# A change to a kernel

A Trainium2 kernel in Tile for eight cores. Each change is traced through the code before it is run; then its result is given, and at the end why.

## The inputs

From the reference program:

~~~python
kernel_name = 'mk_xattn_ffn_d1_seqx_r4_84ec20'
~~~

The reference program's inputs, by name, type and shape, before any split over the cores:

~~~text
x: bfloat16 [32, 112, 512]
ctx_2048: bfloat16 [32, 375, 512]
mask_BxSxS2_ff0: bfloat16 [32, 112, 375]
L0_xattn_wq: bfloat16 [512, 512]
L0_xattn_bq: bfloat16 [512]
L0_xattn_wk: bfloat16 [512, 512]
L0_xattn_bk: bfloat16 [512]
L0_xattn_wv: bfloat16 [512, 512]
L0_xattn_bv: bfloat16 [512]
L0_xattn_wo: bfloat16 [512, 512]
L0_xattn_bo: bfloat16 [512]
L0_ffn_gate_up_proj: bfloat16 [8, 704, 512]
L0_ffn_down_proj: bfloat16 [8, 512, 352]
L0_ffn_router_w: bfloat16 [8, 512]
~~~

## The kernel

This version passes the check below. Parts that the changes do not touch are left out, as marked.

~~~python
import contextlib
import numpy as np
from concourse import mybir
import concourse.bass as bass
from concourse.masks import make_identity
from concourse.libnrt import logical_to_physical_core_id, get_dma_mask_from_physical, PhysicalAddress
BF = mybir.dt.bfloat16
F16 = mybir.dt.float16
F32 = mybir.dt.float32
I32 = mybir.dt.int32
AF = mybir.ActivationFunctionType
OP = mybir.AluOpType
AX = mybir.AxisListType
ET = mybir.EngineType
NB, N, C, L, H, D = 4, 112, 512, 375, 16, 32
E, HID = 8, 352
LP = 384
LC = [128, 128, 119]
MAGIC = 1536.0
ISD = float(np.float32(1.0 / np.sqrt(D)))
SHIFT = 36.0
SUM_LO, SUM_HI = 1e-26, 1e35
MASK_HI, MASK_LO, MASK_OFF = 4.0, -80.0, -1000.0
FORCE_SLOW = False
def input_shard_spec():
    A = ("core_a", "core_b", "hbm")
    return {"x": (A, None, None), "ctx_2048": (A, None, None), "mask_BxSxS2_ff0": (A, None, None)}
def kernel(tc, ins, outs):
# ... lines 29 to 31 left out
    W = {k: ins["L0_xattn_" + k] for k in ("wq", "wk", "wv", "wo", "bq", "bk", "bv", "bo")}
    gup, dp, rw = ins["L0_ffn_gate_up_proj"], ins["L0_ffn_down_proj"], ins["L0_ffn_router_w"]
    outr = out.rearrange("(r b) n c -> r b n c", b=NB)
    pieces = [(0, 2), (2, 3), (3, 4)]
    gath = [nc.dram_tensor(f"gath{b0}", [8, b1 - b0, N, C], BF) for b0, b1 in pieces]
    with contextlib.ExitStack() as st:
        cst = st.enter_context(tc.sbuf_pool(name="cst", bufs=1))
        psM = st.enter_context(tc.psum_pool(name="psM", bufs=2))
        psT = st.enter_context(tc.psum_pool(name="psT", bufs=2))
        sb = st.enter_context(tc.sbuf_pool(name="att", bufs=1))
        gT = cst.tile([128, E, 4, 2 * HID], BF, name="gT")
        dT = cst.tile([128, E, 3, C], BF, name="dT")
        x1 = cst.tile([N, NB, C], F32, name="x1")
        hT = cst.tile([128, 4, NB * N], BF, name="hT")
        cwT = cst.tile([E, NB * N], BF, name="cwT")
        identb = cst.tile([128, 128], BF, name="identb")
        identh = cst.tile([128, 128], F16, name="identh")
        identf = cst.tile([128, 128], F32, name="identf")
        onesf = cst.tile([128, 128], F32, name="onesf")
        sp = contextlib.ExitStack()
        pr = sp.enter_context(tc.sbuf_pool(name="prep", bufs=1))
        xn = sb.tile([N, NB, C], BF, name="xn")
        ofa = sb.tile([128, NB * C], F32, name="ofa")
        wo_n = ofa[:, :2 * C].bitcast(BF).rearrange("p (j c) -> p j c", j=4)
        wo_q = ofa[:, 2 * C:].bitcast(F16).rearrange("p (j c) -> p j c", j=4)
        wn = {"wq": pr.tile([128, 4, C], BF, name="n_wq"), "wo": wo_n}
        wT = {k: sb.tile([128, 4, C], BF, name="T_" + k) for k in ("wk", "wv", "wo")}
        wT["wq"] = pr.tile([128, 4, C], BF, name="T_wq")
        cTs = sb.tile([128, NB, 4, LP], BF, name="cT")
        cT = [cTs[:, b] for b in range(NB)]
        cO = [0, 0, 0, LP - L]
        ctxf = ctx.rearrange("b l c -> (b l) c")
        mk = sb.tile([N, NB, LP], BF, name="mk")
        pb = pr.tile([128, 2, 4], BF, name="pb")
        bvb = sb.tile([128, C], BF, name="bvb")
        bob = sb.tile([128, C], BF, name="bob")
        rwn = sb.tile([E, C], BF, name="rwn")
        nc.gpsimd.memset(mk[:, :, L:], 0.0)
        make_identity(nc, identb[:])
        nc.sync.dma_start(out=xn[:], in_=x.rearrange("b n c -> n b c"))
        nc.scalar.dma_start(out=wn["wq"][:], in_=W["wq"].rearrange("(j p) c -> p j c", p=128))
        def load_ctx(b):
            nc.sync.dma_start_transpose(out=cT[b], in_=ctxf[b * L - cO[b]:b * L - cO[b] + LP])
        nc.sync.dma_start_transpose(out=wT["wk"][:], in_=W["wk"][:, :])
        load_ctx(0)
        nc.sync.dma_start_transpose(out=wT["wv"][:], in_=W["wv"][:, :])
        load_ctx(1)
        nc.sync.dma_start(out=wn["wo"], in_=W["wo"].rearrange("(j p) c -> p j c", p=128))
        nc.sync.dma_start(out=mk[:, :, :L], in_=mask.rearrange("b n l -> n b l"))
        load_ctx(2)
        load_ctx(3)
        for e in range(E):
            nc.sync.dma_start_transpose(out=gT[:, e], in_=gup[e])
            nc.sync.dma_start_transpose(out=dT[:, e, 0:2], in_=dp[e, :, 0:256])
            nc.sync.dma_start_transpose(out=dT[:, e, 2:3], in_=dp[e, :, 224:352])
        nc.gpsimd.dma_start(out=pb[:, 0], in_=W["bq"].rearrange("(j p) -> p j", p=128))
        nc.gpsimd.dma_start(out=pb[:, 1], in_=W["bk"].rearrange("(j p) -> p j", p=128))
        nc.gpsimd.dma_start(out=rwn[:], in_=rw[:, :])
        nc.gpsimd.dma_start(out=bob[:], in_=W["bo"][:].partition_broadcast(128))
        nc.gpsimd.dma_start(out=bvb[:], in_=W["bv"][:].partition_broadcast(128))
        nc.vector.tensor_copy(out=identh[:], in_=identb[:])
        nc.vector.tensor_copy(out=identf[:], in_=identb[:])
        nc.gpsimd.memset(onesf[:], 1.0)
        consts = cst.tile([128, 4], F32, name="consts")
        nc.gpsimd.memset(consts[:, 0:1], -SHIFT)
        nc.gpsimd.memset(consts[:, 1:2], -MAGIC)
        nc.gpsimd.memset(consts[:, 2:3], float(np.e))
        nc.gpsimd.memset(consts[:, 3:4], MAGIC)
        mhalf = cst.tile([128, 4], F32, name="mhalf")
        nc.gpsimd.memset(mhalf[:], -0.5)
        okone = cst.tile([128, 1], BF, name="okone")
        nc.gpsimd.memset(okone[:], 1.0)
        iot = cst.tile([128, E], F32, name="iot")
        for e in range(E):
            nc.gpsimd.memset(iot[:, e:e + 1], float(e))
        kT = sb.tile([128, NB, 4, LP], BF, name="kT")
        V = sb.tile([128, 3, NB * H, D + 1], BF, name="V")
        qT = sb.tile([128, NB, 4, N], BF, name="qT")
# ... lines 110 to 113 left out
        rsum = sb.tile([N, NB, H], F32, name="rsum")
        def quant_scales(pool, am, rows, ncol, tag):
            s = pool.tile([128, ncol], F32, name="s_" + tag)
            inv = pool.tile([128, ncol], F32, name="i_" + tag)
            nc.vector.tensor_scalar(out=s[:rows], in0=am, scalar1=1.0 / 127.0, scalar2=1e-8, op0=OP.mult, op1=OP.max)
            nc.vector.reciprocal(out=inv[:rows], in_=s[:rows])
            return s, inv
        T = dict(PE=0.0, ACT=0.0, DVE=0.0, POOL=0.0)
        R = {}
        taken = dict(mm=0, tr=0, S=0, gu=0)
        depth = dict(mm=2, tr=2, S=2, gu=3)
        streams = []
        HOP = 0.2
        def slot(kind):
            return f"{kind}.{taken[kind] % depth[kind]}"
        def take(kind):
            t = slot(kind)
            taken[kind] += 1
            R.pop(t, None)
            return t
        def use(eng, us, *made):
            T[eng] += us
            for t in made:
                R[t] = T[eng] + HOP
        def reset():
            top = max(T.values())
            for e in T:
                T[e] = top
            for kind in depth:
                for i in range(depth[kind]):
                    R[f"{kind}.{i}"] = 0.0
        def begins(want):
            eng, deps = want
            t = T[eng]
            for d in deps:
                d = d() if callable(d) else slot(d) if d in depth else d
                if d not in R:
                    return None
                t = max(t, R[d])
            return t
        def step(stream):
            eng, t = stream[1][0], begins(stream[1])
            T[eng] = t
            stream[1] = next(stream[2], None)
            if stream[1] is None:
                streams.remove(stream)
        def start(pri, task):
            want = next(task, None)
            if want is not None:
                streams.append([pri, want, task])
                streams.sort(key=lambda x: x[0])
        def run_all():
            while streams:
                able = [(begins(x[1]), x) for x in streams]
                able = [x for x in able if x[0] is not None]
                first = min(x[0] for x in able)
                step(next(x for t, x in able if t <= first + 0.25))
        def tick():
            again = True
            while again:
                again = False
                for x in list(streams):
                    t = begins(x[1])
                    if t is not None and t <= T["PE"] + 0.15:
                        step(x)
                        again = True
        def mm_tile():
            return psM.tile([128, C], F32, name="mm")
        def fold_max(src, rows, op1, op2, dst, tag):
            f1 = pr.tile([128, 4, 256], BF, name="f1")
            f2 = pr.tile([128, 4, 128], BF, name="f2")
            nc.vector.tensor_tensor(out=f1[:rows], in0=src[:rows, :, :256], in1=src[:rows, :, 256:], op=op1)
            nc.vector.tensor_tensor(out=f2[:rows], in0=f1[:rows, :, :128], in1=f1[:rows, :, 128:], op=op2)
            nc.vector.tensor_reduce(out=dst, in_=f2[:rows], axis=AX.X, op=op2)
        sw, inv_w, qh_w = {}, {}, {}
        def w_absmax(k):
            f = pr.tile([128, 4, C], BF, name="wf")
            nc.scalar.activation(out=f[:], in_=wn[k][:], func=AF.Abs)
            return f
        def w_scales(k, f):
            am = sb.tile([128, 4], F32, name="am_" + k)
            fold_max(f, 128, OP.max, OP.max, am[:], k)
            sw[k], inv_w[k] = quant_scales(sb, am[:], 128, 4, k)
        def w_quant(k, js, on_act=True):
            if k not in qh_w:
                qh_w[k] = pr.tile([128, 4, C], F16, name="qh")
            for j in js:
                if on_act:
                    nc.scalar.activation(out=qh_w[k][:, j], in_=wn[k][:, j], func=AF.Identity, bias=consts[:, 3:4], scale=inv_w[k][:, j:j + 1])
                else:
                    nc.vector.tensor_scalar(out=qh_w[k][:, j], in0=wn[k][:, j], scalar1=inv_w[k][:, j:j + 1], scalar2=MAGIC, op0=OP.mult, op1=OP.add)
        def w_transpose(k, ch):
            t = psT.tile([128, 2, C], F16, name="tr")
            for cj in range(2):
                for oj in range(4):
                    nc.tensor.transpose(t[:, cj, oj * 128:(oj + 1) * 128], qh_w[k][:, oj, (2 * ch + cj) * 128:(2 * ch + cj + 1) * 128], identh[:])
            nc.scalar.activation(out=wT[k][:, 2 * ch:2 * ch + 2], in_=t[:], func=AF.Identity, bias=consts[:, 1:2])
        def projK(b, o):
            p, t = mm_tile(), f"k{b}.{o}"
            free = take("mm")
            for k in range(4):
                nc.tensor.matmul(p[:, :L], lhsT=wT["wk"][:, k, o * 128:(o + 1) * 128], rhs=cT[b][:, k, cO[b]:cO[b] + L], start=(k == 0), stop=(k == 3))
            use("PE", 0.77, t)
            eng = "DVE" if b and T["DVE"] + 0.3 < T["ACT"] else "ACT"
            yield eng, [t]
            if eng == "DVE":
                nc.vector.tensor_scalar(out=kT[:, b, o, :L], in0=p[:, :L], scalar1=biasf[:, 1, o:o + 1], scalar2=None, op0=OP.add)
            else:
                nc.scalar.activation(out=kT[:, b, o, :L], in_=p[:, :L], func=AF.Identity, bias=biasf[:, 1, o:o + 1])
            use(eng, 0.5, free, f"K{b}.{o}")
        def projV(b, k):
            p, t = mm_tile(), f"v{b}.{k}"
            free = take("mm")
            for kk in range(4):
                nc.tensor.matmul(p[:LC[k]], lhsT=cT[b][:, kk, cO[b] + k * 128:cO[b] + k * 128 + LC[k]], rhs=wT["wv"][:, kk], start=(kk == 0), stop=(kk == 3))
            pv3 = p[:LC[k]].rearrange("p (h d) -> p h d", d=D)
            use("PE", 1.05, t)
            eng = "DVE" if T["DVE"] < T["ACT"] else "ACT"
            yield eng, [t]
            Vo = V[:LC[k], k, b * H:(b + 1) * H, :D]
            if eng == "DVE":
                nc.vector.tensor_copy(out=Vo, in_=pv3)
            else:
                nc.scalar.copy(out=Vo, in_=pv3)
            use(eng, 0.57, free, f"V{b}.{k}")
        ms = contextlib.ExitStack()
        ms.enter_context(tc.manual_schedule(engines={ET.PE, ET.Activation, ET.DVE, ET.Pool, ET.SP}))
        biasf = sb.tile([128, 2, 4], F32, name="biasf")
        nc.gpsimd.tensor_scalar(out=biasf[:, 1], in0=pb[:, 1], scalar1=1.0, scalar2=None, op0=OP.mult)
        nc.gpsimd.tensor_scalar(out=biasf[:, 0], in0=pb[:, 0], scalar1=ISD, scalar2=None, op0=OP.mult)
        wf = w_absmax("wq")
        st6 = pr.tile([N, NB, 6], F32, name="st6")
        mv = sb.tile([N, NB, 2], F32, name="mv")
        for b in range(NB):
            nc.vector.bn_stats(out=st6[:, b], in_=xn[:, b])
        for b in range(NB):
            nc.vector.bn_aggr(out=mv[:, b], in_=st6[:, b])
        rstd = pr.tile([N, NB], F32, name="rstd")
        nc.vector.tensor_scalar(out=rstd[:], in0=mv[:, :, 1], scalar1=1e-5, scalar2=None, op0=OP.add)
        nc.gpsimd.tensor_tensor(out=rstd[:], in0=rstd[:], in1=mhalf[:N], op=OP.pow)
        w_scales("wq", wf)
        mx = pr.tile([N, 2, NB], F32, name="mx")
        fold_max(xn, N, OP.max, OP.max, mx[:, 0], "a")
        fold_max(xn, N, OP.min, OP.min, mx[:, 1], "b")
        a2 = pr.tile([N, 2, NB], F32, name="a2")
        nc.vector.tensor_tensor(out=a2[:, 0], in0=mx[:, 0], in1=mv[:, :, 0], op=OP.subtract)
        nc.vector.tensor_tensor(out=a2[:, 1], in0=mv[:, :, 0], in1=mx[:, 1], op=OP.subtract)
        aa = pr.tile([N, NB], F32, name="aa")
        nc.vector.tensor_tensor(out=aa[:], in0=a2[:, 0], in1=a2[:, 1], op=OP.max)
        nc.vector.tensor_tensor(out=aa[:], in0=aa[:], in1=rstd[:], op=OP.mult)
        sx, ivx = quant_scales(sb, aa[:], N, NB, "x")
        nc.vector.tensor_tensor(out=ivx[:N], in0=ivx[:N], in1=rstd[:], op=OP.mult)
        qb = pr.tile([N, NB], F32, name="qb")
        nc.vector.tensor_tensor(out=qb[:], in0=ivx[:N], in1=mv[:, :, 0], op=OP.mult)
        nc.vector.tensor_scalar(out=qb[:], in0=qb[:], scalar1=-1.0, scalar2=MAGIC, op0=OP.mult, op1=OP.add)
        qx = pr.tile([N, NB, C], F16, name="qx")
        for b in range(NB):
            nc.vector.tensor_scalar(out=qx[:, b], in0=xn[:, b], scalar1=ivx[:N, b:b + 1], scalar2=qb[:, b:b + 1], op0=OP.mult, op1=OP.add)
        dg = pr.tile([N, NB, N], F32, name="dg")
        for b in range(NB):
            nc.gpsimd.tensor_scalar(out=dg[:, b], in0=identf[:N, :N], scalar1=sx[:N, b:b + 1], scalar2=ISD, op0=OP.mult, op1=OP.mult)
        w_quant("wq", (0, 1))
        list(projK(0, 0))
        list(projK(0, 1))
        w_quant("wq", (2, 3))
        list(projK(0, 2))
        list(projK(0, 3))
        w_transpose("wq", 0)
        w_transpose("wq", 1)
        xT = pr.tile([128, 4, NB * N], BF, name="xT")
        for half in range(2):
            t = psT.tile([128, 2, C], F16, name="tr")
            for jj in range(2):
                for b in range(NB):
                    nc.tensor.transpose(t[:, jj, b * N:(b + 1) * N], qx[:, b, (2 * half + jj) * 128:(2 * half + jj + 1) * 128], identh[:N, :N])
            if half == 0:
                nc.vector.tensor_scalar(out=xT[:, 0:2], in0=t[:, :, :NB * N], scalar1=-MAGIC, scalar2=None, op0=OP.add)
            else:
                nc.scalar.activation(out=xT[:, 2:4], in_=t[:, :, :NB * N], func=AF.Identity, bias=consts[:, 1:2])
        sxp = mm_tile()
        nc.tensor.matmul(sxp[:, :NB * N], lhsT=onesf[:N], rhs=dg[:].rearrange("p b n -> p (b n)"), start=True, stop=True)
        sxb = pr.tile([128, NB * N], F32, name="sxb")
        nc.vector.tensor_copy(out=sxb[:], in_=sxp[:, :NB * N])
        for o in range(4):
            p = mm_tile()
            for k in range(4):
                nc.tensor.matmul(p[:, :NB * N], lhsT=wT["wq"][:, k, o * 128:(o + 1) * 128], rhs=xT[:, k], start=(k == 0), stop=(k == 3))
            qf = pr.tile([128, NB * N], F32, name="qf", bufs=2)
            nc.vector.scalar_tensor_tensor(out=qf[:], in0=p[:, :NB * N], scalar=sw["wq"][:, o:o + 1], in1=sxb[:], op0=OP.mult, op1=OP.mult)
            nc.scalar.activation(out=qT[:, :, o], in_=qf[:].rearrange("p (b n) -> p b n", n=N), func=AF.Identity, bias=biasf[:, 0, o:o + 1])
        rwT = sb.tile([128, 4, E], BF, name="rwT")
        rwp = psT.tile([128, 2, C], BF, name="tr")
        for j in range(4):
            nc.tensor.transpose(rwp[:, 0, j * E:(j + 1) * E], rwn[:, j * 128:(j + 1) * 128], identb[:E, :E])
        nc.vector.tensor_copy(out=rwT[:], in_=rwp[:, 0, :4 * E].rearrange("p (j e) -> p j e", e=E))
        sp.close()
        wk3 = st.enter_context(tc.sbuf_pool(name="wk3", bufs=2, reuse_waits="tile"))
        swo = sb.tile([128, C], F32, name="swo")
        def prep_wo():
            am = sb.tile([128, 4], F32, name="am_wo")
            yield "DVE", ["wo"]
            for j in range(4):
                nc.vector.tensor_reduce(out=am[:, j:j + 1], in_=wn["wo"][:, j], axis=AX.X, op=OP.max, apply_absolute_value=True)
                use("DVE", 0.6)
                yield "DVE", []
            s, inv = quant_scales(sb, am[:], 128, 4, "wo")
            use("DVE", 0.5)
            for j in range(4):
                nc.vector.tensor_scalar(out=wo_q[:, j], in0=wn["wo"][:, j], scalar1=inv[:, j:j + 1], scalar2=MAGIC, op0=OP.mult, op1=OP.add)
            use("DVE", 0.9, "wo_q")
            dgo = wk3.tile([128, C], F32, name="yf", bufs=1)
            yield "POOL", ["wo_q"]
            for j in range(4):
                nc.gpsimd.tensor_scalar(out=dgo[:, j * 128:(j + 1) * 128], in0=identf[:], scalar1=s[:, j:j + 1], scalar2=None, op0=OP.mult)
            use("POOL", 2.3, "dgo")
            for ch in range(2):
                yield "PE", ["wo_q", "tr"]
                free = take("tr")
                t = psT.tile([128, 2, C], F16, name="tr")
                for cj in range(2):
# ... lines 334 to 351 left out
        def small(n, cols, dt=F32):
            return wk3.tile([N, cols], dt, name=n)
        def post(b, slow=False):
# ... lines 355 to 363 left out
            qo = wk3.tile([N, C], F16, name="qo")
# ... lines 365 to 368 left out
            t = psT.tile([128, 2, C], F16, name="tr")
# ... lines 370 to 374 left out
            oT = wk3.tile([128, 4, N], BF, name="oT")
# ... lines 376 to 387 left out
            yf = wk3.tile([128, C], F32, name="yf", bufs=1)
# ... lines 389 to 404 left out
            hb = wk3.tile([N, C], BF, name="hb")
# ... lines 406 to 409 left out
            t = psT.tile([128, 2, C], BF, name="tr")
# ... lines 411 to 445 left out
            t = psT.tile([128, 2, C], BF, name="tr")
# ... lines 447 to 451 left out
        def normalise(O, nh, sums, dst):
            rc = wk3.tile([N, 8], F32, name="rc")
            nc.vector.tensor_copy(out=sums, in_=O[:N, :, D])
            nc.vector.reciprocal(out=rc[:, :nh], in_=sums)
            nc.vector.tensor_tensor(out=dst.rearrange("p (h d) -> p h d", d=D), in0=O[:N, :, :D], in1=rc[:, :nh].unsqueeze(2).to_broadcast([N, nh, D]), op=OP.mult)
        def slow_attn(b, sl):
            with tc.For_i(0, 4) as g:
                qs = sl.tile([128, N], BF, name="qs")
                nc.vector.tensor_copy(out=qs[:], in_=qT[:, bass.ds(b, 1), bass.ds(g, 1), :])
                ks = sl.tile([128, LP], BF, name="ks")
                nc.vector.tensor_copy(out=ks[:], in_=kT[:, bass.ds(b, 1), bass.ds(g, 1), :])
                for j in range(4):
                    S = mm_tile()
                    nc.tensor.matmul(S[:N, :L], lhsT=qs[32 * j:32 * j + 32, :], rhs=ks[32 * j:32 * j + 32, :L], start=True, stop=True, tile_position=(32 * j, 0))
                    sm = sl.tile([N, L], F32, name="sm")
# ... lines 467 to 470 left out
                    pn = sl.tile([N, L], BF, name="pn")
                    nc.scalar.activation(out=pn[:], in_=sm[:], func=AF.Exp, bias=nm[:])
                    t = psT.tile([128, 2, C], BF, name="tr")
                    for k in range(3):
                        nc.tensor.transpose(t[:LC[k], 0, k * N:(k + 1) * N], pn[:, k * 128:k * 128 + LC[k]], identb[:N, :N])
                    pT = sl.tile([128, 3, N], BF, name="pT")
                    for k in range(3):
                        nc.vector.tensor_copy(out=pT[:LC[k], k], in_=t[:LC[k], 0, k * N:(k + 1) * N])
                    O = mm_tile()
# ... lines 480 to 484 left out
                    nc.vector.tensor_tensor(out=o, in0=o, in1=bvb[:N, bass.ds((g * 4 + j) * D, D)], op=OP.add)
        fb = st.enter_context(tc.sbuf_pool(name="ffn", bufs=2, reuse_waits="tile"))
        HO = [0, 128, 224]
        CH = 3 * E
        NP = CH // 2
        at = [fb.tile([128, CH, 128], BF, name="at0", bufs=1)[:], cTs[:, 2:4].rearrange("p b j l -> p (b j l)").rearrange("p (c n) -> p c n", n=128)]
        okv = at[0].rearrange("p c n -> p (c n)")
        okm = okv[:N, :NB * LP].rearrange("p (b l) -> p b l", b=NB)
        okt = okv[:N, NB * LP:(NB + 2) * LP].rearrange("p (b l) -> p b l", b=2)
        outt = wT["wk"][:N]
        cbs, Ys, hs = {}, {}, {}
        def weights(b, e):
            yield "PE", [f"cwT{b}", "mm"]
            free = take("mm")
            cp = mm_tile()
            for i in range(4):
                nc.tensor.matmul(cp[:, i * N:(i + 1) * N], lhsT=identb[:E, e + i:e + i + 1].to_broadcast([E, 128]), rhs=cwT[:, b * N:b * N + N], start=True, stop=True)
            use("PE", 0.23, f"cp{b}.{e}")
            yield "ACT", [f"cp{b}.{e}"]
            cb = fb.tile([128, 4 * N], BF, name="cb", bufs=4)
            nc.scalar.copy(out=cb[:], in_=cp[:, :4 * N])
            use("ACT", 0.43, free, f"cb{b}.{e}")
            for i in range(4):
                yield "DVE", [f"cb{b}.{e}"] + ([f"used{b - 1}.{e + i - 2}"] if b and e + i > 1 else [])
                h = fb.tile([128, 4, N], BF, name="hs", bufs=10)
                nc.vector.tensor_tensor(out=h[:], in0=hT[:, :, b * N:b * N + N], in1=cb[:, i * N:(i + 1) * N].unsqueeze(1).to_broadcast([128, 4, N]), op=OP.mult)
                hs[b, e + i] = h
                use("DVE", 0.3, f"hs{b}.{e + i}")
        last_exp = []
        late_psum = []
        def gu_kind():
            return slot("gu" if late_psum else "mm")
        def gate_up(b, i):
            es = sorted({2 * i // 3, (2 * i + 1) // 3})
            yield "PE", [gu_kind, f"hT{b}"] + (["at0"] if b == 0 else []) + [f"hs{b}.{e}" for e in es]
            if late_psum:
                free = take("gu")
                gu = late_psum[0].tile([128, 4 * 128], F32, name="gu", bufs=3)
            else:
                free = take("mm")
                gu = mm_tile()
            gu = gu[:].rearrange("p (s n) -> p s n", s=4)
            for s in range(4):
                e, j = divmod(2 * i + s % 2, 3)
                o = s // 2 * HID + HO[j]
                for k in range(4):
                    rhs = hs[b, e][:, k] if s > 1 else hT[:, k, b * N:b * N + N]
                    nc.tensor.matmul(gu[:, s, :N], lhsT=gT[:, e, k, o:o + 128], rhs=rhs, start=(k == 0), stop=(k == 3))
                use("PE", 0.23, f"gu{b}.{i}.{s}")
                if s == 1:
                    yield "PE", []
            for c in (2 * i, 2 * i + 1):
                if c % 3 == 2:
                    R[f"used{b}.{c // 3}"] = T["PE"]
            start(0, act(b, i, gu, free))
        def act(b, i, gu, free):
            yield "ACT", [f"gu{b}.{i}.1"]
            sg = fb.tile([128, 2, N], BF, name="sg", bufs=4)
            a = at[b % 2][:, 2 * i:2 * i + 2, :N]
            th = None
            if last_exp:
                nc.scalar.activation(out=sg[:], in_=gu[:, 0:2, :N], func=AF.Silu)
            else:
                th = fb.tile([128, 2, N], F32, name="th", bufs=1)
# ... lines 549 to 560 left out
        def slow_gate_up(e, sl):
# ... lines 562 to 565 left out
            cb = sl.tile([128, N], BF, name="scb")
            nc.scalar.copy(out=cb[:], in_=cp[:, :N])
            hse = sl.tile([128, 4, N], BF, name="shs")
            nc.vector.tensor_tensor(out=hse[:], in0=hT[:, :, :N], in1=cb[:].unsqueeze(1).to_broadcast([128, 4, N]), op=OP.mult)
            for j in range(3):
# ... lines 571 to 574 left out
                sg = sl.tile([128, N], BF, name="ssg")
                nc.scalar.activation(out=sg[:], in_=gu[:, :N], func=AF.Silu)
                nc.vector.tensor_tensor(out=at[0][:, bass.ds(e * 3 + j, 1), :N], in0=gu[:, 256:256 + N], in1=sg[:], op=OP.mult)
        def down(b, c):
            e, i = divmod(c, 3)
            if c == 0:
                Ys[b] = late_psum[0].tile([128, C], F32, name="Y", bufs=1)
            nc.tensor.matmul(Ys[b][:], lhsT=at[b % 2][:, c], rhs=dT[:, e, i], start=(c == 0), stop=(c == CH - 1))
            use("PE", 0.26)
            if c == CH - 1:
                nc.vector.tensor_tensor(out=outt[:, b], in0=Ys[b][:N], in1=x1[:, b], op=OP.add)
# ... lines 586 to 634 left out
        flags = sb.tile([1, 1], I32, name="flags")
        tmk = sb.tile([1, 1], F32, name="tmk")
        def check():
            yield "DVE", [f"of{b}.{h}" for b in range(NB) for h in range(2)]
            ok = wk3.tile([N, 2, NB, H], F32, name="ok", bufs=1)
# ... lines 640 to 648 left out
            tot = wk3.tile([1, 1], F32, name="tot", bufs=1)
            nc.vector.tensor_reduce(out=tot[:], in_=p[:1, :2 * NB * H], axis=AX.X, op=OP.add)
            good = float(N * NB * (LP + 2 * H))
            nc.vector.tensor_scalar(out=flags[:], in0=tot[:], scalar1=tmk[:], scalar2=good + (1.0 if FORCE_SLOW else 0.0), op0=OP.add, op1=OP.is_lt)
            use("DVE", 0.6, free)
        spP = contextlib.ExitStack()
        pp = spP.enter_context(tc.sbuf_pool(name="pp", bufs=1, reuse_waits="tile"))
        spS = contextlib.ExitStack()
        psS = spS.enter_context(tc.psum_pool(name="psS", bufs=2))
        Pt = [pp.tile([128, 3, H * N + 16], BF, name=f"P{i}") for i in range(2)]
        for i in range(2):
            nc.gpsimd.memset(Pt[i][:, :, H * N:], 0.0)
        ets, Ss = {}, {}
        def exp_mask(b, mt, free):
            yield "ACT", [f"mt{b}"]
            ets[b] = pp.tile([128, 3, N], BF, name="et", bufs=2)
            nc.scalar.activation(out=ets[b][:], in_=mt[:, 0, :3 * N].rearrange("p (k n) -> p k n", n=N), func=AF.Exp)
            use("ACT", 0.34, free, f"et{b}")
        def scores():
            for b in range(NB):
                yield "PE", ["tr", "mk"] + ([f"mul{b - 2}.{k}" for k in range(3)] if b > 1 else [])
                free = take("tr")
                mt = psT.tile([128, 2, C], BF, name="tr")
                for k in range(3):
                    nc.tensor.transpose(mt[:, 0, k * N:(k + 1) * N], mk[:, b, k * 128:(k + 1) * 128], identb[:N, :N])
                use("PE", 0.17, f"mt{b}")
                start(0, exp_mask(b, mt, free))
                for k in range(3):
                    for jh in range(2):
                        yield "PE", ["S", "qT"] + [f"K{b}.{o}" for o in range(4)]
                        free = take("S")
                        S = psS.tile([128, 2, C], F32, name="S")
                        for g in range(4):
                            for j in (2 * jh, 2 * jh + 1):
                                nc.tensor.matmul(S[:, j % 2, g * N:(g + 1) * N], lhsT=kT[32 * j:32 * j + 32, b, g, k * 128:(k + 1) * 128],
                                                 rhs=qT[32 * j:32 * j + 32, b, g], start=True, stop=True, tile_position=(32 * j, 0))
                        Ss[b, k, jh] = S, free
                        use("PE", 0.3, f"S{b}.{k}.{jh}")
        def exps():
            for b in range(NB):
                for k in range(3):
                    for jh in range(2):
                        yield "ACT", [f"S{b}.{k}.{jh}"] + ([f"pv{b - 2}.0", f"pv{b - 2}.1"] if b > 1 else [])
                        S, free = Ss[b, k, jh]
                        Pv = Pt[b % 2][:, k, :H * N].rearrange("p (g j n) -> p j g n", j=4, n=N)
                        nc.scalar.activation(out=Pv[:, 2 * jh:2 * jh + 2], in_=S[:, :, :4 * N].rearrange("p j (g n) -> p j g n", n=N), func=AF.Exp, bias=consts[:, 0:1])
                        use("ACT", 0.89, free, f"P{b}.{k}.{jh}")
            last_exp.append(True)
            spS.close()
            late_psum.append(st.enter_context(tc.psum_pool(name="psF", bufs=2)))
        def mask_mult(ks, eng, step, us):
            for b in range(NB):
                for k in ks:
                    for h in range(0, H, step):
                        yield eng, [f"P{b}.{k}.0", f"P{b}.{k}.1", f"et{b}"]
                        pk = Pt[b % 2][:LC[k], k, h * N:(h + step) * N].rearrange("p (h n) -> p h n", n=N)
                        (nc.gpsimd if eng == "POOL" else nc.vector).tensor_tensor(out=pk, in0=pk, in1=ets[b][:LC[k], k:k + 1, :].to_broadcast([LC[k], step, N]), op=OP.mult)
                        use(eng, us, *([f"mul{b}.{k}"] if h + step == H else []))
        def norm(b, hh, O, free):
            yield "DVE", [f"pv{b}.{hh}"]
            normalise(O[:, :8 * (D + 1)].rearrange("p (h d) -> p h d", d=D + 1), 8, rsum[:, b, hh * 8:hh * 8 + 8], ofa[:N, b * C + hh * 256:b * C + (hh + 1) * 256])
            use("DVE", 0.75, free, f"on{b}.{hh}")
            yield "POOL", [f"on{b}.{hh}"]
            o = ofa[:N, b * C + hh * 256:b * C + (hh + 1) * 256]
            nc.gpsimd.tensor_tensor(out=o, in0=o, in1=bvb[:N, hh * 256:(hh + 1) * 256], op=OP.add)
            use("POOL", 0.57, f"of{b}.{hh}")
        def pv():
            for b in range(NB):
                P = Pt[b % 2]
                for hh in range(2):
                    yield "PE", ["mm"] + [f"mul{b}.{k}" for k in range(3)] + [f"V{b}.{k}" for k in range(3)] + ["wo_q" if b < 2 else "wo_done"]
                    free = take("mm")
                    O = mm_tile()
                    for h8 in range(8):
                        h = hh * 8 + h8
                        for k in range(3):
                            nc.tensor.matmul(O[:, h8 * (D + 1):(h8 + 1) * (D + 1)], lhsT=P[:LC[k], k, h * N:h * N + 128], rhs=V[:LC[k], k, b * H + h], start=(k == 0), stop=(k == 2))
                    use("PE", 0.66, f"pv{b}.{hh}")
                    start(0, norm(b, hh, O, free))
        def project():
            for v in range(NB):
                for f, b, i in [(projV, v, i) for i in range(3)] + [(projK, v + 1, i) for i in range(4) if v + 1 < NB]:
                    yield "PE", ["mm", f"c{b}", "wv"]
                    start(0, f(b, i))
        def pairs():
            for i in range(NP):
                yield from gate_up(0, i)
        def clear_dT():
            for e in range(E):
                yield "POOL", ["dT"]
                nc.gpsimd.memset(dT[0:32, e, 2], 0.0)
                use("POOL", 0.46)
        def then(*tasks):
            for t in tasks:
                yield from t
        reset()
        base = T["PE"]
        for t, at_us in dict(wo=0.0, mk=0.0, wv=1.5, c0=0.0, c1=1.0, c2=6.0, c3=8.0, dT=40.0).items():
            R[t] = base + at_us
        T["ACT"] = base + 1.25
        T["DVE"] = base + 0.65
        R["qT"] = T["ACT"] + HOP
        R["mm.0"] = R["mm.1"] = base + 0.6
        start(2, exps())
        start(1, scores())
        start(3, mask_mult((0,), "POOL", 4, 1.0))
        start(4, mask_mult((1, 2), "DVE", H, 1.0))
        start(1, pv())
        start(1, then(post(0), weights(0, 0), weights(0, 4)))
# ... lines 758 to 763 left out
        start(6, pairs())
        run_all()
        behind = nc.gpsimd.memset(cst.tile([1, 1], F32, name="mark")[:], 0.0)
        ms.close()
        for p in range(len(pieces)):
            tc.hold_ready_signals([list(range(8))], behind.ins, stream=f"piece{p}")
        ms.enter_context(tc.manual_schedule(engines={ET.PE, ET.Activation, ET.DVE, ET.Pool, ET.SP}))
        spP.close()
        flag = nc.values_load(flags[:], engines=[ET.PE, ET.Activation, ET.DVE, ET.Pool, ET.SP], min_val=0, max_val=1)
        with tc.If(flag > 0):
            with tc.sbuf_pool(name="slow", bufs=2) as sl:
                with tc.For_i(0, NB) as bi:
                    slow_attn(bi, sl)
                with tc.For_i(0, 2) as bi:
                    for _ in post(bi, slow=True):
                        pass
                with tc.For_i(0, E) as ei:
                    slow_gate_up(ei, sl)
        nc.gpsimd.memset(at[1][:, :, N:], 0.0)
        nc.scalar.activation(out=cst.tile([1, 1], F32, name="table")[:], in_=consts[:1, 0:1], func=AF.Silu)
# ... lines 784 to 819 left out
~~~

## The check

Each version is built for the chip and then run in the instruction-level simulator with its race detector on. The run must end, and the outputs must be finite and agree with the reference within bounds. A version can fail by a data race, a semaphore race, a deadlock, NaN or inf, wrong values, a read of memory that it has not written, or a refusal by the build. The simulator fills memory that was never written with NaN and refuses most reads of bytes that still belong to an earlier tile. Tile gives a tile its slot at its first write; tiles of one tag take their slots in the order in which the code first writes them, while other ready work may be reordered; a deadlock over slots is found when the kernel is built. The race detector takes semaphore waits and drains, with what follows from them, as order. Queue order serves between TensorE's matmuls and transposes, except in the row-tile case below; on another engine it does not order a compute instruction's write after an earlier compute instruction's read, whatever the distance. It also counts as data races, when nothing orders them, two engines on one PSUM bank and 32-partition quadrant, reads included; two matmuls from different row tiles of one tiling mode into one bank and quadrant; and two Pool instructions in which different Q7 cores both read or both write the same 16 partitions, the cores being counted from each operand's start partition. A wait on an engine's compute instruction covers its earlier compute instructions. Most reads of SBUF or PSUM bytes last written under another tensor's name are refused, padding included.

## Change 1, to the kernel above

~~~diff
--- before.py
+++ after.py
@@ -56,7 +56,13 @@
         wo_q = ofa[:, 2 * C:].bitcast(F16).rearrange("p (j c) -> p j c", j=4)
         wn = {"wq": pr.tile([128, 4, C], BF, name="n_wq"), "wo": wo_n}
         wT = {k: sb.tile([128, 4, C], BF, name="T_" + k) for k in ("wk", "wv", "wo")}
-        wT["wq"] = pr.tile([128, 4, C], BF, name="T_wq")
+        room = gT[:, 5:8].rearrange("p e k n -> p (e k n)")
+        wT["wq"] = room[:, :2048].rearrange("p (k c) -> p k c", k=4)
+        qx = room[:N, 2048:4096].bitcast(F16).rearrange("p (b c) -> p b c", b=NB)
+        xT = room[:, 4096:5888].rearrange("p (k m) -> p k m", k=4)
+        sxb = room[:, 5888:6784].bitcast(F32)
+        dg = room[:N, 6784:7680].bitcast(F32).rearrange("p (b n) -> p b n", b=NB)
+        qf = room[:, 7680:8576 - 128].bitcast(F32)
         cTs = sb.tile([128, NB, 4, LP], BF, name="cT")
         cT = [cTs[:, b] for b in range(NB)]
         cO = [0, 0, 0, LP - L]
@@ -180,8 +186,9 @@
         def mm_tile():
             return psM.tile([128, C], F32, name="mm")
         def fold_max(src, rows, op1, op2, dst, tag):
-            f1 = pr.tile([128, 4, 256], BF, name="f1")
-            f2 = pr.tile([128, 4, 128], BF, name="f2")
+            nb = src.shape[1]
+            f1 = pr.tile([128, 4, 256], BF, name="f1")[:, :nb]
+            f2 = pr.tile([128, 4, 128], BF, name="f2")[:, :nb]
             nc.vector.tensor_tensor(out=f1[:rows], in0=src[:rows, :, :256], in1=src[:rows, :, 256:], op=op1)
             nc.vector.tensor_tensor(out=f2[:rows], in0=f1[:rows, :, :128], in1=f1[:rows, :, 128:], op=op2)
             nc.vector.tensor_reduce(out=dst, in_=f2[:rows], axis=AX.X, op=op2)
@@ -244,63 +251,91 @@
         wf = w_absmax("wq")
         st6 = pr.tile([N, NB, 6], F32, name="st6")
         mv = sb.tile([N, NB, 2], F32, name="mv")
-        for b in range(NB):
-            nc.vector.bn_stats(out=st6[:, b], in_=xn[:, b])
-        for b in range(NB):
-            nc.vector.bn_aggr(out=mv[:, b], in_=st6[:, b])
-        rstd = pr.tile([N, NB], F32, name="rstd")
-        nc.vector.tensor_scalar(out=rstd[:], in0=mv[:, :, 1], scalar1=1e-5, scalar2=None, op0=OP.add)
-        nc.gpsimd.tensor_tensor(out=rstd[:], in0=rstd[:], in1=mhalf[:N], op=OP.pow)
+        rstd = sb.tile([N, NB], F32, name="rstd")
+        mx = pr.tile([N, 2, NB], F32, name="mx")
+        a2 = pr.tile([N, 2, NB], F32, name="a2")
+        aa = sb.tile([N, NB], F32, name="aa")
+        qb = sb.tile([N, NB], F32, name="qb")
+        def x_stats(b0, b1):
+            for b in range(b0, b1):
+                nc.vector.bn_stats(out=st6[:, b], in_=xn[:, b])
+            for b in range(b0, b1):
+                nc.vector.bn_aggr(out=mv[:, b], in_=st6[:, b])
+            r = rstd[:, b0:b1]
+            nc.vector.tensor_scalar(out=r, in0=mv[:, b0:b1, 1], scalar1=1e-5, scalar2=None, op0=OP.add)
+            nc.gpsimd.tensor_tensor(out=r, in0=r, in1=mhalf[:N, :b1 - b0], op=OP.pow)
+            fold_max(xn[:, b0:b1], N, OP.max, OP.max, mx[:, 0, b0:b1], "a")
+            fold_max(xn[:, b0:b1], N, OP.min, OP.min, mx[:, 1, b0:b1], "b")
+            nc.vector.tensor_tensor(out=a2[:, 0, b0:b1], in0=mx[:, 0, b0:b1], in1=mv[:, b0:b1, 0], op=OP.subtract)
+            nc.vector.tensor_tensor(out=a2[:, 1, b0:b1], in0=mv[:, b0:b1, 0], in1=mx[:, 1, b0:b1], op=OP.subtract)
+            nc.vector.tensor_tensor(out=aa[:, b0:b1], in0=a2[:, 0, b0:b1], in1=a2[:, 1, b0:b1], op=OP.max)
+            nc.vector.tensor_tensor(out=aa[:, b0:b1], in0=aa[:, b0:b1], in1=r, op=OP.mult)
+        def x_quant(b0, b1):
+            sx, ivx = quant_scales(sb, aa[:, b0:b1], N, b1 - b0, f"x{b0}")
+            nc.vector.tensor_tensor(out=ivx[:N], in0=ivx[:N], in1=rstd[:, b0:b1], op=OP.mult)
+            q = qb[:, b0:b1]
+            nc.vector.tensor_tensor(out=q, in0=ivx[:N], in1=mv[:, b0:b1, 0], op=OP.mult)
+            nc.vector.tensor_scalar(out=q, in0=q, scalar1=-1.0, scalar2=MAGIC, op0=OP.mult, op1=OP.add)
+            for b in range(b0, b1):
+                nc.vector.tensor_scalar(out=qx[:, b], in0=xn[:, b], scalar1=ivx[:N, b - b0:b - b0 + 1], scalar2=qb[:, b:b + 1], op0=OP.mult, op1=OP.add)
+                nc.gpsimd.tensor_scalar(out=dg[:, b], in0=identf[:N, :N], scalar1=sx[:N, b - b0:b - b0 + 1], scalar2=ISD, op0=OP.mult, op1=OP.mult)
+        def queries(b0, b1):
+            n0, n = b0 * N, (b1 - b0) * N
+            for half in range(2):
+                yield "PE", ["tr", f"qx{b0}"]
+                free = take("tr")
+                t = psT.tile([128, 2, C], F16, name="tr")
+                for jj in range(2):
+                    for b in range(b0, b1):
+                        nc.tensor.transpose(t[:, jj, (b - b0) * N:(b - b0 + 1) * N], qx[:, b, (2 * half + jj) * 128:(2 * half + jj + 1) * 128], identh[:N, :N])
+                use("PE", 0.12 * (b1 - b0), f"xt{b0}")
+                yield "ACT", [f"xt{b0}"]
+                nc.scalar.activation(out=xT[:, 2 * half:2 * half + 2, n0:n0 + n], in_=t[:, :, :n], func=AF.Identity, bias=consts[:, 1:2])
+                use("ACT", 0.1 + 2 * n * 0.00083, free, f"xT{b0}")
+            yield "PE", ["mm", f"qx{b0}"]
+            free = take("mm")
+            p = mm_tile()
+            nc.tensor.matmul(p[:, :n], lhsT=onesf[:N], rhs=dg[:, b0:b1].rearrange("p b n -> p (b n)"), start=True, stop=True)
+            use("PE", 0.0021 * n, f"sxp{b0}")
+            yield "ACT", [f"sxp{b0}"]
+            nc.scalar.copy(out=sxb[:, n0:n0 + n], in_=p[:, :n])
+            use("ACT", 0.1 + n * 0.00083, free, f"sx{b0}")
+            for o in range(4):
+                yield "PE", ["mm", f"xT{b0}", "wqT"]
+                free = take("mm")
+                p = mm_tile()
+                for k in range(4):
+                    nc.tensor.matmul(p[:, :n], lhsT=wT["wq"][:, k, o * 128:(o + 1) * 128], rhs=xT[:, k, n0:n0 + n], start=(k == 0), stop=(k == 3))
+                use("PE", 0.002 * n + 0.03, f"qp{b0}.{o}")
+                start(0, bias_q(b0, b1, o, p, free))
+        def bias_q(b0, b1, o, p, free):
+            n0, n = b0 * N, (b1 - b0) * N
+            yield "DVE", [f"qp{b0}.{o}", f"sx{b0}"]
+            f = qf[:, :n] if b0 else qf[:, o % 2 * N:o % 2 * N + N]
+            nc.vector.scalar_tensor_tensor(out=f, in0=p[:, :n], scalar=sw["wq"][:, o:o + 1], in1=sxb[:, n0:n0 + n], op0=OP.mult, op1=OP.mult)
+            use("DVE", 0.1 + n * 0.00105, free)
+            T["ACT"] = max(T["ACT"], T["DVE"] + HOP)
+            nc.scalar.activation(out=qT[:, b0:b1, o], in_=f.rearrange("p (b n) -> p b n", n=N), func=AF.Identity, bias=biasf[:, 0, o:o + 1])
+            use("ACT", 0.1 + n * 0.00083, f"Q{b0}.{o}")
+        def prepared():
+            x_quant(1, NB)
+            use("DVE", 2.6, "qx1")
+        x_stats(0, 1)
+        x_quant(0, 1)
         w_scales("wq", wf)
-        mx = pr.tile([N, 2, NB], F32, name="mx")
-        fold_max(xn, N, OP.max, OP.max, mx[:, 0], "a")
-        fold_max(xn, N, OP.min, OP.min, mx[:, 1], "b")
-        a2 = pr.tile([N, 2, NB], F32, name="a2")
-        nc.vector.tensor_tensor(out=a2[:, 0], in0=mx[:, 0], in1=mv[:, :, 0], op=OP.subtract)
-        nc.vector.tensor_tensor(out=a2[:, 1], in0=mv[:, :, 0], in1=mx[:, 1], op=OP.subtract)
-        aa = pr.tile([N, NB], F32, name="aa")
-        nc.vector.tensor_tensor(out=aa[:], in0=a2[:, 0], in1=a2[:, 1], op=OP.max)
-        nc.vector.tensor_tensor(out=aa[:], in0=aa[:], in1=rstd[:], op=OP.mult)
-        sx, ivx = quant_scales(sb, aa[:], N, NB, "x")
-        nc.vector.tensor_tensor(out=ivx[:N], in0=ivx[:N], in1=rstd[:], op=OP.mult)
-        qb = pr.tile([N, NB], F32, name="qb")
-        nc.vector.tensor_tensor(out=qb[:], in0=ivx[:N], in1=mv[:, :, 0], op=OP.mult)
-        nc.vector.tensor_scalar(out=qb[:], in0=qb[:], scalar1=-1.0, scalar2=MAGIC, op0=OP.mult, op1=OP.add)
-        qx = pr.tile([N, NB, C], F16, name="qx")
-        for b in range(NB):
-            nc.vector.tensor_scalar(out=qx[:, b], in0=xn[:, b], scalar1=ivx[:N, b:b + 1], scalar2=qb[:, b:b + 1], op0=OP.mult, op1=OP.add)
-        dg = pr.tile([N, NB, N], F32, name="dg")
-        for b in range(NB):
-            nc.gpsimd.tensor_scalar(out=dg[:, b], in0=identf[:N, :N], scalar1=sx[:N, b:b + 1], scalar2=ISD, op0=OP.mult, op1=OP.mult)
+        x_stats(1, NB)
         w_quant("wq", (0, 1))
         list(projK(0, 0))
         list(projK(0, 1))
         w_quant("wq", (2, 3))
+        w_transpose("wq", 0)
+        w_transpose("wq", 1)
         list(projK(0, 2))
         list(projK(0, 3))
-        w_transpose("wq", 0)
-        w_transpose("wq", 1)
-        xT = pr.tile([128, 4, NB * N], BF, name="xT")
-        for half in range(2):
-            t = psT.tile([128, 2, C], F16, name="tr")
-            for jj in range(2):
-                for b in range(NB):
-                    nc.tensor.transpose(t[:, jj, b * N:(b + 1) * N], qx[:, b, (2 * half + jj) * 128:(2 * half + jj + 1) * 128], identh[:N, :N])
-            if half == 0:
-                nc.vector.tensor_scalar(out=xT[:, 0:2], in0=t[:, :, :NB * N], scalar1=-MAGIC, scalar2=None, op0=OP.add)
-            else:
-                nc.scalar.activation(out=xT[:, 2:4], in_=t[:, :, :NB * N], func=AF.Identity, bias=consts[:, 1:2])
-        sxp = mm_tile()
-        nc.tensor.matmul(sxp[:, :NB * N], lhsT=onesf[:N], rhs=dg[:].rearrange("p b n -> p (b n)"), start=True, stop=True)
-        sxb = pr.tile([128, NB * N], F32, name="sxb")
-        nc.vector.tensor_copy(out=sxb[:], in_=sxp[:, :NB * N])
-        for o in range(4):
-            p = mm_tile()
-            for k in range(4):
-                nc.tensor.matmul(p[:, :NB * N], lhsT=wT["wq"][:, k, o * 128:(o + 1) * 128], rhs=xT[:, k], start=(k == 0), stop=(k == 3))
-            qf = pr.tile([128, NB * N], F32, name="qf", bufs=2)
-            nc.vector.scalar_tensor_tensor(out=qf[:], in0=p[:, :NB * N], scalar=sw["wq"][:, o:o + 1], in1=sxb[:], op0=OP.mult, op1=OP.mult)
-            nc.scalar.activation(out=qT[:, :, o], in_=qf[:].rearrange("p (b n) -> p b n", n=N), func=AF.Identity, bias=biasf[:, 0, o:o + 1])
+        reset()
+        R["qx0"] = R["wqT"] = 0.0
+        start(0, queries(0, 1))
+        run_all()
         rwT = sb.tile([128, 4, E], BF, name="rwT")
         rwp = psT.tile([128, 2, C], BF, name="tr")
         for j in range(4):
@@ -675,7 +710,7 @@
                 start(0, exp_mask(b, mt, free))
                 for k in range(3):
                     for jh in range(2):
-                        yield "PE", ["S", "qT"] + [f"K{b}.{o}" for o in range(4)]
+                        yield "PE", ["S"] + [f"Q{min(b, 1)}.{o}" for o in range(4)] + [f"K{b}.{o}" for o in range(4)]
                         free = take("S")
                         S = psS.tile([128, 2, C], F32, name="S")
                         for g in range(4):
@@ -745,10 +780,8 @@
         base = T["PE"]
         for t, at_us in dict(wo=0.0, mk=0.0, wv=1.5, c0=0.0, c1=1.0, c2=6.0, c3=8.0, dT=40.0).items():
             R[t] = base + at_us
-        T["ACT"] = base + 1.25
-        T["DVE"] = base + 0.65
-        R["qT"] = T["ACT"] + HOP
-        R["mm.0"] = R["mm.1"] = base + 0.6
+        prepared()
+        start(2, queries(1, NB))
         start(2, exps())
         start(1, scores())
         start(3, mask_mult((0,), "POOL", 4, 1.0))
~~~

### Trace

1. The hunks in order.
 a. `room = gT[:, 5:8]...`: T_wq, `qx`, `xT`, `sxb`, `dg` and `qf` become views of `gT`, the gate/up weight tile; the tile T_wq in `pr` goes.
 b. `fold_max`: `f1` and `f2` are cut to `src.shape[1]`.
 c. The preparation is split into `x_stats`, `x_quant`, `queries`, `bias_q` and `prepared`; `rstd`, `aa` and `qb` move to `sb`; the xT, sxp and query blocks become generators over "tr" and "mm".
 d. `scores` waits on `Q0.o` or `Q1.o` instead of "qT".
 e. At the start of the main schedule `prepared()` and `start(2, queries(1, NB))` replace constants.

2. Layout of `room`. `gT` is `[128, 8, 4, 704]` in BF, so one expert has 4*704 = 2816 elements and three have 8448. The views are wq 0..2047, qx 2048..4095, xT 4096..5887, sxb 5888..6783, dg 6784..7679 and qf 7680..8447. Shapes: qx 2048 = 4*512 at two bytes; xT 1792 = 4*448; sxb 896 BF = 448 fp32; dg 448 fp32 = 4*112; qf 768 BF = 384 fp32, and the largest use is 3*112 = 336. For image 0, `o % 2 * N + N` reaches at most 224. Nothing overlaps and nothing leaves the tile. Offsets are even, so the fp32 bitcasts start on 4 bytes.

3. Who else writes those bytes? The only printed writer is `nc.sync.dma_start_transpose(out=gT[:, e], in_=gup[e])` inside `for e in range(E)`, with E = 8. It covers e = 5, 6 and 7, and the code has it before the `w_transpose`, `x_quant` and `queries` writes. No hunk touches that loop: the diff goes from line 62 to line 186 with a constant shift of 6.

4. What order follows? Tile tracks write-after-write by the order of the code. Hence the DMA into `gT[:, 5]` comes first, and `qx`, written by `nc.vector.tensor_scalar(out=qx[:, b], ...)`, waits for it and lands on top. That is no race and no read of foreign bytes, since every view belongs to `gT`. But are the weights brought back? After `queries(1, NB)` no printed line loads `gup[5]` to `gup[7]` again, and the changed version adds none. The left-out lines are outside the diff; in the version before it they had no cause to reload weights that were intact.

5. Who reads them next? `gate_up` runs `lhsT=gT[:, e, k, o:o + 128]` for every pair i up to NP - 1 = 11. First trip i = 0: chunks 0 and 1, e = 0, intact. Middle trip i = 7: chunks 14 and 15, so e = 4 j = 2 and e = 5 j = 0. Last trip i = 11: chunks 22 and 23, e = 7. So from i = 7 the stationary operand is scratch.

6. What numbers does it hold? Expert 5 has local elements 0..2815: wq fills 0..2047, and 2048..2815 are the first 768 elements of qx on partitions 0..111. Block k = 3 is local 2112..2815, wholly qx: gate columns 0..351 and up columns 352..703. A qx element is an fp16 number 1536 + q with |q| up to about 127. In fp16 the step in 1024..2048 is 1, so 1536 has bits 0x6600. Read as BF, 0x6600 has exponent 204 and is near 2^77, about 1.5e23. So each gate column of expert 5 sums 112 terms of about 1e23 times `hT`.

7. Does that stay finite? The gate PSUM is about 1e24, finite in fp32, and the up PSUM is of the same order times the routing weight carried by `hs`. Their product is about 1e48 for a routed token with a positive gate, beyond fp32 and BF range of about 3.4e38, so it is inf. The body of `act` is partly left out; `slow_gate_up` shows the form, up times Silu of gate, and `act` takes the same `gu` and writes `at`. With infs of both signs in `at`, `down` takes them as an operand.

8. A second source. qf in expert 7 holds fp32 query products. Read as pairs of BF, the low half of an fp32 is an almost arbitrary 16-bit pattern, and one in about 256 has all exponent bits set. With 336 words on 128 partitions that is some 168 patterns of inf or NaN, at local 2048..2719, in blocks k = 2 and k = 3. The matmul then takes them as an operand directly, gate included, with no need for the product. This agrees with step 7.

9. Would anything stop earlier? `prepared()` runs after `sp.close()`. It reads `aa`, `rstd`, `qb` and `mv`, all in `sb`, with `xn` and `identf`, and writes `qx` and `dg`; none is a `pr` tile. `mx` and `a2` stay in `pr`, but both `x_stats` calls precede the close. `queries(1, NB)` reads room, `sw["wq"]` from `sb`, `onesf` and `biasf`. No use of a closed pool is found.

10. Build-time stalls. `run_all` after `start(0, queries(0, 1))`: `reset()` sets tr and mm to 0.0, `qx0` and `wqT` are set, `xt0`, `xT0`, `sxp0` and `sx0` are made by the generator, and each `bias_q` returns its `free`. For o = 2 the slot comes back from o = 0. In the main run `reset()` does not drop `wqT`, `prepared()` makes `qx1`, and `Q1.o` is produced by `bias_q`, so `scores` at b = 1 can start. "qT" has no reader left. Not a deadlock.

11. Operands. `fold_max(xn[:, 0:1], ...)` gives `nb` = 1, and `f2[:rows]` is [112, 1, 128] against `mx[:, 0, 0:1]`: shapes agree. The Pool `pow` and `dg` work in SBUF only. `scalar_tensor_tensor` has one PSUM input, p, and one SBUF tensor, as the Trainium skill's PSUM page allows. The `sxp` copy moves to ScalarE, which may read PSUM. One buffer qf for images 1..3 is rewritten for each o, and Tile makes the next DVE write wait on ScalarE's read.

12. DMA waits. The first `qx` write waits for transposes late on the SP queue. Those loads fill tiles that no compute writes beforehand, so it is slow but not a cycle.

13. Weighing. One fault is certain on every schedule: experts 5 to 7 of `gT` are loaded first and then overwritten by scratch that is never replaced. Read as BF weights, qx bits of about 1e23 overflow and qf low halves carry NaN patterns. Plain wrong values are the runner-up, but magnitudes favour non-finite numbers being met first. The forecast is that the run ends its attention part in order and that inf or NaN appears in the FFN.

Verdict before the run: it produces NaN or inf (chance of passing: 3 in 100).

### Result

The version produced NaN or inf.

~~~text
concourse.bass_interp.WorkerFailure: Worker process crashed during simulation: 1 (exit code 1), 2 (exit code 1), 3 (exit code 1), 4 (exit code 1), 5 (exit code 1), 6 (exit code 1), 7 (exit code 1), 8 (exit code 1)
Worker 1 raised bass_rust.NonfiniteError: unnamed has 176 nonfinite elements, 1.2276785714285714%
(The other workers' errors are in this exception's `raised`, and on stderr.)
~~~

## Trying a fix

Steps 3 to 5 found it: experts 5 to 7 of `gT` are loaded before `room` overwrites them. The message's 176 of 14336 (128 times 112) fits one `gu[:, s, :N]` block, but names no instruction. The load must follow the last `qf` read and precede `gate_up` pair 7.

~~~diff
--- before.py
+++ after.py
@@ -88,5 +88,6 @@
         load_ctx(3)
         for e in range(E):
-            nc.sync.dma_start_transpose(out=gT[:, e], in_=gup[e])
+            if e < 5:
+                nc.sync.dma_start_transpose(out=gT[:, e], in_=gup[e])
             nc.sync.dma_start_transpose(out=dT[:, e, 0:2], in_=dp[e, :, 0:256])
             nc.sync.dma_start_transpose(out=dT[:, e, 2:3], in_=dp[e, :, 224:352])
@@ -318,4 +319,8 @@
             nc.scalar.activation(out=qT[:, b0:b1, o], in_=f.rearrange("p (b n) -> p b n", n=N), func=AF.Identity, bias=biasf[:, 0, o:o + 1])
             use("ACT", 0.1 + n * 0.00083, f"Q{b0}.{o}")
+            if b0 and o == 3:
+                for e in range(5, E):
+                    nc.sync.dma_start_transpose(out=gT[:, e], in_=gup[e])
+                R["gT"] = T["ACT"] + 12.0
         def prepared():
             x_quant(1, NB)
@@ -552,5 +557,5 @@
         def gate_up(b, i):
             es = sorted({2 * i // 3, (2 * i + 1) // 3})
-            yield "PE", [gu_kind, f"hT{b}"] + (["at0"] if b == 0 else []) + [f"hs{b}.{e}" for e in es]
+            yield "PE", [gu_kind, f"hT{b}"] + (["at0"] if b == 0 else []) + (["gT"] if i >= 7 else []) + [f"hs{b}.{e}" for e in es]
             if late_psum:
                 free = take("gu")
~~~

The last `bias_q` of images 1 to 3 is traced after every use of `room`, so the three loads wait for those reads, and the "gT" name keeps pair 7 and later behind them in the code. No tile is added. The risks are the SP order beside left-out transfers, since these transposes now start later, and a numeric or ordering fault that the overwritten weights hid. Neither shows in the printed lines, so a pass is likely. Chance of passing: 80 in 100.

The patched version passed the check.

The run passed, so the later load of experts 5 to 7 cures the fault and leaves the scratch in `gT`. The patch gives up the early start of those three loads. It does not show which instruction met the 176 elements, nor that the "gT" wait was needed: no run tested that hunk alone, and the 12.0 is a modelled time. The patched version was not run on a chip.

## Why change 1 failed

Rule, from the code: `gT` is a weight tile that `gate_up` reads after this scratch is written, so the scratch in it must be finished before the weights for those bytes are loaded. Tile keeps the order of the code for overlapping accesses, so a load that stands first is the one that is lost. Before the change the same loop was harmless, because the scratch lived in `pr` tiles.

On a chip the same overwritten weights would spoil three experts' results, so the code shows real harm; that was not run.

The trace in hindsight. Steps 3 to 5 decided it.

Recounted: the 8*2816 layout, pair 7 reaching expert 5, 0x6600 as about 2^77, and 43008/256 = 168 patterns all hold. Step 8 leaves out `sxb`, whose 448 low halves per partition are also odd patterns, at local 256 to 1151 of expert 7, and the diagonal of `dg`, at local 1152 to 2047. It also counts inf and NaN patterns alone. If the matmul ran with it, such a weight would spoil a whole row of 112 tokens, and 176 is no multiple of 112, so in a `gu` output they alone do not give the count; large finite patterns that overflow for some tokens can.

Step 7 rests on the left-out body of `act`. The patterns of step 8 also come late: expert 7 is first read in pair 10. The message counts 14336 elements, while `a` over two chunks has 28672 and Y has 65536; the left-out lines of `act` may work on one chunk at a time, which is 128 by 112 too. The score matmuls and image 0's query matmuls write 128 by 112 outputs too. The patched version runs those with the same code and passes, which points to the FFN but does not tell a `gu` matmul from a write in `act`.

The builds settle step 10: no stall over slots. The patched version has the same preparation, but without the wait of step 12 on the loads of experts 5 to 7.

To carry over. When a change places scratch in a tile that a load fills, find the load in code order: unless the loaded data has had its last use before the scratch is written, the load must come after the last use of the scratch and before the first use of the loaded data.
